# A change to a kernel

A Trainium2 kernel in raw Bass. Each change is traced through the code before it is run; then its result is given, and at the end why.

## The inputs

The reference program's inputs, by name, type and shape:

~~~text
x: float32 [2, 64, 1024]
ctx_4096: float32 [2, 1024, 1024]
L0_xattn_x1_scale: float32 [1]
L0_xattn_x1_zp: float32 [1]
L0_xattn_x2_scale: float32 [1]
L0_xattn_x2_zp: float32 [1]
L0_attn_wq: float32 [1024, 1024]
L0_attn_bq: float32 [1024]
L0_attn_wk: float32 [1024, 256]
L0_attn_bk: float32 [256]
L0_attn_wv: float32 [1024, 256]
L0_attn_bv: float32 [256]
L0_ffn_A: float32 [64, 16, 1024]
L0_ffn_B: float32 [64, 1024, 16]
L0_ffn_Wr: float32 [64, 1024]
L1_xattn_affine_w: float32 [16]
L1_xattn_affine_b: float32 [1]
L1_attn_Wq: float32 [1024, 1024]
L1_attn_Wk: float32 [1024, 256]
L1_attn_Wv: float32 [1024, 256]
L1_attn_Wo: float32 [1024, 1024]
L1_ffn_route_w: float32 [8, 1024]
L1_ffn_A: float32 [8, 16, 1024]
L1_ffn_Bw: float32 [8, 1024, 16]
~~~

## The kernel

This version passes the check below. Parts that the changes do not touch are left out, as marked.

~~~python
from contextlib import ExitStack
import numpy as np
import concourse.bass as bass
from concourse import mybir
F32 = mybir.dt.float32
BF16 = mybir.dt.bfloat16
U32 = mybir.dt.uint32
ALU = mybir.AluOpType
ACT = mybir.ActivationFunctionType
AX = mybir.AxisListType
P = 128
NB = 2
S = 64
D = 1024
KT = D // P
HALF = 512
H, KV, DH = 32, 8, 32
DKV = KV * DH
NPTS = 1024
NN = 16
TILES = NB * NPTS // P
# ... lines 22 to 26 left out
SCALING0 = 2.0
QMAX = 255.0
QMID = 128.0
MAGIC = 12582912.0
# ... lines 31 to 37 stand in the diff
C_ALL = 289
def shape_constants():
    c = np.zeros((P, C_ALL), np.float32)
    c[:, C_ID:C_ID + P] = np.eye(P, dtype=np.float32)
    half = DH // 2
    inv = (1.0 / np.float32(10000.0) ** (np.arange(half, dtype=np.float32) / np.float32(half))).astype(np.float32)
    pos = (np.arange(P) % S).astype(np.float32)
    ang = (pos[:, None] * inv[None, :]).astype(np.float32)
    c[:, C_COS:C_COS + DH] = np.tile(np.cos(ang), (1, 2))
    c[:, C_SIN:C_SIN + DH] = np.concatenate([-np.sin(ang), np.sin(ang)], axis=1)
    c[:, C_MASK:C_MASK + S] = np.where(np.arange(S)[None, :] <= pos[:, None], 0.0, MASKED)
    c[:, C_IOTA:C_IOTA + HI] = np.arange(HI)
    c[:, C_PCOL] = np.arange(P)
    f = np.arange(P) % S
    for b in range(NB):
        for j in range(4):
            c[:, C_SELJ + 4 * b + j] = (np.arange(P) // S == b) & (f % 4 == j)
    c[:, C_SELK:C_SELK + NN] = (f // 4)[:, None] == np.arange(NN)[None, :]
    return c
def build(nc, A, out):
    with ExitStack() as ctx:
        sems = {}
        def sem(name):
            if name not in sems:
                sems[name] = ctx.enter_context(nc.semaphore(name))
            return sems[name]
        def sb(name, shape, dt=F32):
            return ctx.enter_context(nc.sbuf_tensor(name, shape, dt))
        ring = sb("ring", [P, 4 * 2048])
        arc = sb("arc", [P, 8192])
        ard = sb("ard", [P, 8192])
        are = sb("are", [P, 12288])
        x = sb("x", [P, D])
        xn = sb("xn", [P, D])
        xnT = sb("xnT", [P, D])
        bufX = sb("bufX", [P, 2048])
        bufY = sb("bufY", [P, 2048])
        bufZ = sb("bufZ", [P, 1280])
        vsb = sb("vsb", [P, NB, DKV])
        hioh = sb("hioh", [P, TILES * NN, HI], BF16)
        knn_d = sb("knn_d", [P, NPTS])
        knn_rows = sb("knn_rows", [P, 2 * NPTS])
        wrT = sb("wrT", [P, KT, EXPERTS])
# ... lines 81 to 87 stand in the diff
        sden = sb("sden", [P, H])
        v8 = sb("v8", [P, 4, 8])
        idx = sb("idx", [P, TILES, NN], U32)
        lohi = sb("lohi", [P, P], U32)
        lof = sb("lof", [P, P])
        loT = sb("loT", [P, P], BF16)
        rt = sb("rt", [P, 6 * EXPERTS])
        tbl = bufZ[:, 0:192].rearrange("p (t c) -> p t c", t=3)
        tpart = sb("tpart", [P, 3, 64], BF16)
        wsel = sb("wsel", [P, 24])
        veps = sb("veps", [P, 1])
        bperm = sb("bperm", [P, 2 * HALF])
        onesr = bufY[0:1, 1536:1536 + P]
        xout = bufX[:, 0:D]
        ident = cst[:, C_ID:C_ID + P]
        cosb = cst[:, C_COS:C_COS + DH]
        sinb = cst[:, C_SIN:C_SIN + DH]
        maskb = cst[:, C_MASK:C_MASK + S]
# ... lines 106 to 108 left out
        r1, r2, d1, d2, ss = (sc2[:, i:i + 1] for i in range(5))
        dist_ps = ctx.enter_context(nc.psum_tensor("dist_ps", [P, NPTS], F32))
        bank = [dist_ps[:, 0:HALF], dist_ps[:, HALF:NPTS]] + [
            ctx.enter_context(nc.psum_tensor(f"bank{i}", [P, HALF], F32))[:, :] for i in range(2, 8)]
        c2 = arc[:, :].bitcast(BF16).rearrange("p (b k n) -> p b k n", b=NB, k=KT)
        BT = arc[:, :].rearrange("p (c n) -> p c n", c=KT)
        Wo = arc[:, :].rearrange("p (k n) -> p k n", k=KT)
        AT = ard[:, :].rearrange("p (k n) -> p k n", k=KT)
        Wq1 = ard[:, :].rearrange("p (k n) -> p k n", k=KT)
        W0 = are[:, :].rearrange("p (k n) -> p k n", k=KT)
        Wkv1 = are[:, 8192:12288].rearrange("p (k n) -> p k n", k=KT)
# ... lines 120 to 126 left out
        c1T = xnT[:, :].bitcast(BF16).rearrange("p (k b m) -> p k b m", k=KT, b=NB)
        xnTk = xnT[:, :].rearrange("p (k m) -> p k m", k=KT)
# ... lines 129 to 133 left out
        gcopy = [bufZ[:, 256 + HALF * i:256 + HALF * (i + 1)] for i in range(2)]
        masked = [bufX[:, HALF * i:HALF * (i + 1)] for i in range(4)]
# ... lines 136 to 143 left out
        w1T = knn_rows[:, 0:KT * (EXP1 + P)].rearrange("p (k n) -> p k n", k=KT)
        def layer_weights(l):
            if l == 0:
                return (lambda k, h: W0[:, k, h * HALF:(h + 1) * HALF], lambda k: W0[:, k, D:D + DKV],
                        lambda k: W0[:, k, D + DKV:D + 2 * DKV])
            return (lambda k, h: Wq1[:, k, h * HALF:(h + 1) * HALF], lambda k: Wkv1[:, k, 0:DKV],
# ... lines 150 to 157 left out
        def _(sp):
# ... lines 159 to 188 left out
            for i in range(4):
                sp.wait_ge(sem("c2_ready"), 5 + i)
                load(slot[i].rearrange("p (c n) -> p c n", c=2),
                     A["L0_ffn_A"].rearrange("(c k) r d -> (k r) c d", c=KT)[:, 2 * i:2 * i + 2, :], f"ld_a{i}")
# ... lines 193 to 200 left out
            def low_row(b):
# ... lines 202 to 205 left out
                load(LOb[b][0:1, :], lo_scratch[b].rearrange("p n -> (p n)").unsqueeze(0), f"row_done{b}")
# ... lines 207 to 214 left out
            load(Wo, A["L1_attn_Wo"].rearrange("(k p) n -> p k n", p=P), "ld_wo")
# ... lines 216 to 219 left out
        def _(pe):
            mm, tp = nc.tensor.matmul, nc.tensor.transpose
            def dist(t):
                b, u, n4 = t // 8, (t // 4) % 2, t % 4
                if t == 0:
                    pe.wait_ge(sem("ld_knn"), 8 * 16)
                if t:
                    pe.wait_ge(sem("dist_free"), t)
                q = knn_L[:, b, :].rearrange("r (u i n) -> r u n i", u=2, n=4)[:, u, n4, :]
                for h in range(2):
                    m = mm(bank[h][:, :], q, knn_R[:, b, h * HALF:(h + 1) * HALF], start=True, stop=True)
                m.then_inc(sem("dist_ready"), 1)
            def transpose_x(n):
                for h in range(2):
                    pe.wait_ge(sem("xn_ready"), 2 * NORM_OF[n] + h + 1)
                    for k in range(4 * h, 4 * h + 4):
                        m = tp(bank[2 + h][:, (k % 4) * P:(k % 4 + 1) * P], xn[:, k * P:(k + 1) * P], ident)
                    m.then_inc(sem("xnT_filled"), 1)
            def prep(g, bk):
# ... lines 239 to 243 left out
                for q in range(4):
                    if g < 16:
                        k, c = 2 * j + q // 2, q % 2
                        src = slot[s][:, c * D + k * P:c * D + (k + 1) * P]
                    else:
                        o = (g % 2) * HALF + q * P
                        src = permuted[(g - 16) // 2][:, o:o + P]
                    m = tp(bank[bk][:, q * P:(q + 1) * P], src, ident)
                m.then_inc(sem("prep_filled"), 1)
            def preps(first, n, banks):
                for i in range(n):
                    if i >= len(banks):
                        pe.wait_ge(sem("prep_evac"), first + i - len(banks) + 1)
                    prep(first + i, banks[i % len(banks)])
            def qkv(l, at):
                wq, wk, wv = layer_weights(l)
                groups = [(bank[4], lambda k: wq(k, 0), 0, HALF, "q_filled", "ld_wq"),
                          (bank[5], lambda k: wq(k, 1), HALF, HALF, "q_filled", "ld_wq"),
                          (bank[6][:, 0:DKV], wk, D, DKV, "k_filled", "ld_wk"),
                          (bank[7][:, 0:DKV], wv, D + DKV, DKV, "qkv_done", "ld_wv")]
                for g, (o, w, k0, n, filled, loaded) in enumerate(groups):
                    if l == 0:
                        mm(o, onesr[:, :], bias[:, k0:k0 + n], start=True, stop=False)
                    pe.wait_ge(sem(loaded), 16 * (l + 1))
                    for k in range(KT):
                        if (g, k) in at:
                            dist(at[g, k])
                        m = mm(o, xnTk[:, k, :], w(k), start=(l == 1 and k == 0), stop=(k == KT - 1))
                    m.then_inc(sem(filled), 1)
# ... lines 273 to 278 stand in the diff
                    pe.wait_ge(sem("ld_wr"), 16)
                    for k in range(KT):
                        m = tp(bank[4][:, k * EXPERTS:(k + 1) * EXPERTS], wrraw[:, k * P:(k + 1) * P],
                               ident[0:EXPERTS, 0:EXPERTS])
                    m.then_inc(sem("wrT_filled"), 1)
                    dist(7)
                    preps(*prep_a)
                    pe.wait_ge(sem("prep_evac"), prep_a[0] + prep_a[1])
                pe.wait_ge(sem("rope_done"), 3 * (l + 1))
                for h in range(2):
                    for c in range(4):
                        m = tp(bank[2 + h][:, c * P:(c + 1) * P], bufX[:, (4 * h + c) * P:(4 * h + c + 1) * P], ident)
                    m.then_inc(sem("qT_filled"), 1)
                for a in range(2):
                    m = tp(bank[6][:, a * P:(a + 1) * P], bufX[:, D + a * P:D + (a + 1) * P], ident)
                m.then_inc(sem("kT_filled"), 1)
                pe.wait_ge(sem("qkT_ready"), 3 * (l + 1))
                def scores(r):
                    for a in range(2):
                        for j in range(4):
                            for b in range(NB):
                                m = mm(bank[2 + r][S * b:S * b + S, (4 * a + j) * S:(4 * a + j + 1) * S],
                                       qT[32 * r:32 * r + 32, 4 * a + j, S * b:S * b + S],
                                       kTt[32 * r:32 * r + 32, a, S * b:S * b + S], start=True, stop=True)
                    m.then_inc(sem("scores_filled"), 1)
                def probs_transposed(r):
                    pe.wait_ge(sem("probs_ready"), 4 * l + r + 1)
                    for c in range(4):
                        m = tp(bank[2 + r][:, c * P:(c + 1) * P], bufY[:, r * HALF + c * P:r * HALF + (c + 1) * P], ident)
                    m.then_inc(sem("PT_filled"), 1)
                for r in range(3):
                    scores(r)
                if l == 0:
                    scores(3)
                    dist(8)
                    pe.wait_ge(sem("v_ready"), 4)
                    preps(*prep_b)
                    dist(9)
# ... lines 317 to 322 left out
                for r in range(4):
                    if r < 3:
                        probs_transposed(r + 1)
                    pe.wait_ge(sem("PT_ready"), 4 * l + r + 1)
                    for c in range(4):
                        g = 4 * (c // 2) + r
# ... lines 329 to 345 stand in the diff
                    for h in range(2):
                        m = mm(bank[4 + 2 * b + h][:, :], c1T[:, k, b, :], c2[:, b, k, h * HALF:(h + 1) * HALF],
                               start=(k == 0), stop=(k == KT - 1))
                if i % 4 == 3:
                    m.then_inc(sem("xattn0_filled"), 1)
            dist(2)
            transpose_x(1)
            pe.wait_ge(sem("xnT_ready"), 6)
# ... lines 354 to 360 stand in the diff
            pe.wait_ge(sem("xnT_ready"), 8)
            for k in range(KT):
                m = mm(bank[6][:, 0:EXPERTS], xnTk[:, k, :], wrT[:, k, :], start=(k == 0), stop=(k == KT - 1))
            m.then_inc(sem("route_filled"), 1)
            for h in range(2):
                for k in range(KT):
                    if k == 2:
                        dist(11 + h)
                    m = mm(bank[4 + h][:, :], xnTk[:, k, :], AT[:, k, h * HALF:(h + 1) * HALF],
                           start=(k == 0), stop=(k == KT - 1))
# ... lines 371 to 377 stand in the diff
                for c in range(4):
                    m = tp(bank[2 + h][:, c * P:(c + 1) * P], xn[:, (4 * h + c) * P:(4 * h + c + 1) * P], ident)
                m.then_inc(sem("hgT_filled"), 1)
# ... lines 381 to 388 stand in the diff
            pe.wait_ge(sem("lo_ready"), 2)
            tp(bank[0][:, P:2 * P], lof[:, :], ident).then_inc(sem("loT_filled"), 1)
            pe.wait_ge(sem("ld_f1"), 48)
            for h in range(2):
                for k in range(4):
                    m = tp(bank[2 + h][:, k * P:(k + 1) * P], a1raw[:, (4 * h + k) * P:(4 * h + k + 1) * P], ident)
                m.then_inc(sem("f1_filled"), 1)
            for h in range(2):
                pe.wait_ge(sem("perm_ready"), 9)
                for i in range(4):
                    m = tp(bank[4 + h][:, i * P:(i + 1) * P], permuted[8][:, (4 * h + i) * P:(4 * h + i + 1) * P], ident)
# ... lines 400 to 402 left out
            for hi in range(HI):
                m = mm(bank[6][:, 8 * hi:8 * hi + 8], xn[:, hi * LO:(hi + 1) * LO], wsel[:, 16:24], start=True, stop=True)
            m.then_inc(sem("table_filled"), 1)
            for k in range(KT):
                m = tp(bank[7][:, k * EXP1:(k + 1) * EXP1], rwraw[:, k * P:(k + 1) * P], ident[0:EXP1, 0:EXP1])
# ... lines 408 to 410 left out
            for g in range(TILES):
# ... lines 412 to 414 left out
                if g >= 4:
                    pe.wait_ge(sem("gather_copied") if g % 2 else sem("gather_masked"), g // 2 - 1)
                for kk in range(NN):
                    blk = (g % 8) * NN + kk
                    for part in range(3):
# ... lines 420 to 446 stand in the diff
            for k in range(KT):
                m = mm(bank[6][:, 0:EXP1 + P], xnTk[:, k, :], w1T[:, k, :], start=(k == 0), stop=(k == KT - 1))
            m.then_inc(sem("h1_filled"), 1)
            pe.wait_ge(sem("wh_ready"), 1)
            tp(bank[7][:, 0:P], xn[:, 0:P], ident).then_inc(sem("whT_filled"), 1)
            pe.wait_ge(sem("whT_ready"), 1)
            for h in range(2):
                mm(bank[4 + h][:, :], xnTk[:, 0, :], BT1[:, h * HALF:(h + 1) * HALF], start=True, stop=True)\
                    .then_inc(sem("ffn1_filled"), 1)
        @block.scalar
        def _(act):
            cp = nc.scalar.copy
# ... lines 459 to 462 left out
            def permute(u):
# ... lines 464 to 469 left out
                cp(permuted[u].rearrange("p (i k r) -> p i k r", i=8, k=8), src).then_inc(sem("perm_ready"), 1)
            def evac_preps(first, n, banks):
                for i in range(n):
                    g, bk = first + i, banks[i % len(banks)]
                    act.wait_ge(sem("prep_filled"), g + 1)
                    s, j = (g // 4) % 4, g % 4
                    if g < 16:
                        dst = AT[:, 2 * j:2 * j + 2, 256 * s:256 * s + 256]
                        src = bank[bk][:, :].rearrange("p (k n) -> p k n", k=2)
                    else:
                        dst = BT[:, 2 * s + j // 2, (j % 2) * HALF:(j % 2 + 1) * HALF]
                        src = bank[bk][:, :]
                    cp(dst, src).then_inc(sem("prep_evac"), 1)
            def attention(l, prep_a, prep_b):
                if prep_a:
                    act.wait_ge(sem("wrT_filled"), 1)
                    cp(wrT[:, :, :].rearrange("p k e -> p (k e)"), bank[4][:, :]).then_inc(sem("wrT_ready"), 1)
                    evac_preps(*prep_a)
                act.wait_ge(sem("qkv_done"), l + 1)
                for b in range(NB):
                    for dup in range(2):
                        cp(vsb[S * dup:S * dup + S, b, :], bank[7][S * b:S * b + S, 0:DKV]).then_inc(sem("v_ready"), 1)
                for h in range(2):
                    act.wait_ge(sem("qT_filled"), 2 * l + h + 1)
                    cp(bufZ[:, h * HALF:(h + 1) * HALF], bank[2 + h][:, :]).then_inc(sem("qkT_ready"), 1)
                act.wait_ge(sem("kT_filled"), l + 1)
                cp(bufZ[:, D:D + 2 * P], bank[6][:, 0:2 * P]).then_inc(sem("qkT_ready"), 1)
                def exponentials(r):
                    act.wait_ge(sem("scores_shifted"), 4 * l + r + 1)
                    p = bufY[:, r * HALF:(r + 1) * HALF]
                    nc.scalar.activation(p, p, ACT.Exp, scale=ATTN_SCALE).then_inc(sem("probs_ready"), 1)
                def evac_probs(r):
                    act.wait_ge(sem("PT_filled"), 4 * l + r + 1)
                    cp(bufX[:, r * HALF:(r + 1) * HALF], bank[2 + r][:, :]).then_inc(sem("PT_ready"), 1)
                exponentials(0)
                exponentials(1)
                if l == 0:
                    exponentials(2)
                    exponentials(3)
                    evac_preps(*prep_b)
                    for r in range(4):
                        evac_probs(r)
                else:
                    for r in range(2):
                        evac_probs(r)
                        exponentials(2 + r)
                    evac_probs(2)
                    evac_probs(3)
# ... lines 518 to 520 left out
            for i, n in enumerate(("L0_xattn_x1_scale", "L0_xattn_x1_zp", "L0_xattn_x2_scale", "L0_xattn_x2_zp")):
# ... lines 522 to 525 left out
            for n, (o, w) in (("L0_attn_bq", (0, D)), ("L0_attn_bk", (D, DKV)), ("L0_attn_bv", (D + DKV, DKV))):
                load(bufY[0:1, o:o + w], A[n].unsqueeze(0), "ld_bias")
# ... lines 528 to 531 left out
            for h in range(2):
                act.wait_ge(sem("xnT_filled"), h + 1)
                for b in range(NB):
                    src = bank[2 + h][:, :].rearrange("p (k m) -> p k m", k=4)[:, :, S * b:S * b + S]
                    cp(c1T[:, 4 * h:4 * h + 4, b, S * b:S * b + S], src).then_inc(sem("xnT_ready"), 1)
            for i in range(2, 8):
                scale_ctx(i)
            for b in range(NB):
                act.wait_ge(sem("xattn0_filled"), b + 1)
                o, s = S * b, S * (1 - b)
                for h in range(2):
                    nc.scalar.activation(bufX[o:o + S, h * HALF:(h + 1) * HALF], bank[4 + 2 * b + h][s:s + S, :],
                                         ACT.Copy, scale=sc2[s:s + S, 2:3]).then_inc(sem("colsum_ready"), 1)
            act.wait_ge(sem("xattn0_filled"), 2)
            def evac_stage(n):
                for h in range(2):
                    act.wait_ge(sem("xnT_filled"), 2 * n + h + 1)
                    cp(xnT[:, h * HALF:(h + 1) * HALF], bank[2 + h][:, :]).then_inc(sem("xnT_ready"), 1)
            evac_stage(1)
# ... lines 551 to 557 stand in the diff
            act.wait_ge(sem("route_top"), 1)
            nc.scalar.activation(rt[:, 256:320], rt[:, 0:64], ACT.Exp, bias=rstd[:, 2:3]).then_inc(sem("route_exp"), 1)
            for u in range(4, 8):
                permute(u)
            evac_preps(24, 8, (2, 3))
            for h in range(2):
                act.wait_ge(sem("hgT_filled"), h + 1)
                cp(xnT[:, h * HALF:(h + 1) * HALF], bank[2 + h][:, :]).then_inc(sem("hgT_ready"), 1)
# ... lines 566 to 569 left out
            cp(loT[:, :], bank[0][:, P:2 * P]).then_inc(sem("loT_ready"), 1)
            act.wait_ge(sem("dist_ready"), TILES)
            for h in range(2):
                act.wait_ge(sem("f1_filled"), h + 1)
                cp(w1T[:, 4 * h:4 * h + 4, EXP1:EXP1 + P], bank[2 + h][:, :].rearrange("p (k n) -> p k n", k=4))\
                    .then_inc(sem("f1_evac"), 1)
            act.wait_ge(sem("tile_done"), TILES)
            for h in range(2):
                act.wait_ge(sem("f1_filled"), h + 3)
# ... lines 579 to 585 stand in the diff
                cp(gcopy[p % 2], bank[3 + 2 * (p % 2)][:, :]).then_inc(sem("gather_copied"), 1)
            evac_stage(3)
# ... lines 588 to 594 stand in the diff
        @block.vector
        def _(dve):
            v = nc.vector
            chain = [0]
            def link(ins):
                chain[0] += 1
                ins.then_inc(sem("dve_chain"), 1)
# ... lines 602 to 609 stand in the diff
                for h in range(2):
                    c = slice(h * HALF, (h + 1) * HALF)
                    ins = v.tensor_scalar(xn[:, c], x[:, c], mv[:, 0:1], rstd[:, 0:1], ALU.subtract, ALU.mult)
                    if n:
                        ins.then_inc(sem("xn_ready"), 1)
                return ins
# ... lines 616 to 635 left out
            def high_parts(b):
                ib = idx[:, 8 * b:8 * b + 8, :].rearrange("p t k -> p (t k)")
                link(v.tensor_scalar(lohi[:, :], ib, 7, None, ALU.logical_shift_right))
                link(v.tensor_tensor(hioh[:, P * b:P * b + P, :], lohi[:, :].unsqueeze(2).to_broadcast([P, P, HI]),
                                     iota8.unsqueeze(1).to_broadcast([P, P, HI]), ALU.is_equal))
            def onehot(q):
                b, c = q // 4, q % 4
                dve.wait_ge(sem("lo_bcast"), q + 1)
                a = LOb[b][:, 4096 * c:4096 * c + 4096]
                v.tensor_scalar(a, a, pcol, None, ALU.is_equal).then_inc(sem("onehot_ready"), 1)
            def round_ctx(i):
                dve.wait_ge(sem("ctx_scaled"), i + 1)
                v.tensor_scalar(slot[i % 4], slot[i % 4], QMAX, MAGIC, ALU.min, ALU.add).then_inc(sem("ctx_rounded"), 1)
            def rope(src, lo, g):
                hd, nr = DH // 2, src.shape[1] // (g * DH)
                ps = src.rearrange("p (r j d) -> p r j d", j=g, d=DH)
                flat, prod = bufX[:, lo:lo + nr * g * DH], bufZ[:, lo:lo + nr * g * DH]
                dst = flat.rearrange("p (j r d) -> p r j d", j=g, d=DH)
                a = prod.rearrange("p (j r d) -> p r j d", j=g, d=DH)
                def table(t, w):
                    return t.unsqueeze(1).unsqueeze(1).to_broadcast([P, nr, g, w])
                v.tensor_tensor(a, ps, table(cosb, DH), ALU.mult)
                v.tensor_tensor(dst[:, :, :, 0:hd], ps[:, :, :, hd:DH], table(sinb[:, 0:hd], hd), ALU.mult)
                link(v.tensor_tensor(dst[:, :, :, hd:DH], ps[:, :, :, 0:hd], table(sinb[:, hd:DH], hd), ALU.mult))
                v.tensor_tensor(flat, flat, prod, ALU.add).then_inc(sem("rope_done"), 1)
            def attention(l, mid, late):
                for h in range(2):
                    dve.wait_ge(sem("q_filled"), 2 * l + h + 1)
                    rope(bank[4 + h], h * HALF, 4)
                    for t in mid[h]:
                        neighbours(t)
                dve.wait_ge(sem("k_filled"), l + 1)
                rope(bank[6][:, 0:DKV], D, 1)
                for t in mid[2]:
                    neighbours(t)
                smv = smx[:, :].rearrange("p (a r j) -> p r a j", a=2, r=4)
                sdv = sden[:, :].rearrange("p (a r j) -> p r a j", a=2, r=4)
                for r in range(4):
                    dve.wait_ge(sem("scores_filled"), 4 * l + r + 1)
                    ps = bank[2 + r][:, :].rearrange("p (c m) -> p c m", c=8)
                    pd = bufY[:, r * HALF:(r + 1) * HALF].rearrange("p (c m) -> p c m", c=8)
                    mx = rt[:, 8 * r:8 * r + 8]
                    if l:
                        link(v.tensor_tensor(pd, ps, maskb.unsqueeze(1).to_broadcast([P, 8, S]), ALU.add))
                        ps = pd
                    link(v.tensor_reduce(mx, ps, AX.X, ALU.max))
                    v.tensor_tensor(pd, ps, mx.unsqueeze(2).to_broadcast([P, 8, S]), ALU.subtract)\
                        .then_inc(sem("scores_shifted"), 1)
                if late:
                    neighbours(late[0])
                    low_parts(0)
                    high_parts(0)
                for r in range(4):
                    dve.wait_ge(sem("probs_ready"), 4 * l + r + 1)
                    ins = v.tensor_reduce(sdv[:, r], bufY[:, r * HALF:(r + 1) * HALF].rearrange("p (a j m) -> p a j m", a=2, j=4),
                                          AX.X, ALU.add)
                link(ins)
# ... lines 693 to 708 stand in the diff
            link(v.tensor_scalar(pts[:, 2, :], left[:, 2, :], -0.5, None, ALU.mult))
            link(v.tensor_copy(ptp[:, 0], pts[:, :, :]))
            link(v.tensor_tensor(left[:, :, :], pts[:, :, :], ptp[:, 0], ALU.subtract))
            link(v.tensor_copy(ptp[:, 1], left[:, :, :]))
# ... lines 713 to 716 left out
            def quantiser():
                dve.wait_ge(sem("ld_scal"), 64)
                v.reciprocal(sc2[:, 0:1], s1).then_inc(sem("scal_ready"), 1)
                v.reciprocal(sc2[:, 1:2], s2).then_inc(sem("scal_ready"), 1)
                v.tensor_scalar(sc2[:, 2:3], z1, -1.0, QMID, ALU.mult, ALU.add).then_inc(sem("scal_ready"), 1)
                v.tensor_scalar(sc2[:, 3:4], z2, -1.0, QMID, ALU.mult, ALU.add).then_inc(sem("scal_ready"), 1)
                v.tensor_tensor(sc2[:, 4:5], s1, s2, ALU.mult).then_inc(sem("scal_ready"), 1)
                dve.wait_ge(sem("scal_ready"), 5)
            dve.wait_ge(sem("ld_x"), 16)
            statistics(0)
            link(statistics(1))
            link(normalise(0, quantiser))
            link(v.tensor_scalar(xn[:, :], xn[:, :], r1, z1, ALU.mult, ALU.add))
# ... lines 730 to 740 stand in the diff
            link(v.tensor_tensor(wsel[:, 0:16], cst[:, C_SELK:C_SELK + NN], scal[:, 4:20], ALU.mult))
# ... lines 742 to 750 stand in the diff
                for h in range(2):
                    dve.wait_ge(sem("colsum_ready"), 2 * b + h + 1)
                    ins = v.scalar_tensor_tensor(out=bufX[o:o + S, D + h * HALF:D + (h + 1) * HALF],
                                                 in0=bank[4 + 2 * b + h][o:o + S, :], scalar=sc2[o:o + S, 7:8],
                                                 in1=bufX[o:o + S, h * HALF:(h + 1) * HALF], op0=ALU.add, op1=ALU.add)
                    if b:
                        link(ins)
                        xs = x[:, h * HALF:(h + 1) * HALF]
                        link(v.scalar_tensor_tensor(out=xs, in0=bufX[:, D + h * HALF:D + (h + 1) * HALF], scalar=ss,
                                                    in1=xs, op0=ALU.mult, op1=ALU.add))
                        ins = statistics(h)
            link(ins)
# ... lines 763 to 773 stand in the diff
            link(v.tensor_copy(s, bank[6][:, 0:EXPERTS]))
            link(v.max(v8[:, 2, :], s))
            link(v.match_replace(s1_, v8[:, 2, :], s, LOWEST))
            v.tensor_scalar(rstd[:, 2:3], v8[:, 2, 0:1], -1.0, None, ALU.mult).then_inc(sem("route_top"), 1)
# ... lines 778 to 782 left out
            link(v.tensor_tensor(G, ex, sel, ALU.mult))
            link(v.tensor_reduce(sc2[:, 9:10], G, AX.X, ALU.add))
            link(v.reciprocal(sc2[:, 10:11], sc2[:, 9:10]))
            link(v.tensor_scalar(sc2[:, 11:12], sc2[:, 10:11], SCALING0, None, ALU.mult))
            for h in range(2):
# ... lines 788 to 790 left out
                v.tensor_tensor(xn[:, h * HALF:(h + 1) * HALF].rearrange("p (e r) -> p e r", r=RANK),
                                bank[4 + h][:, :].rearrange("p (e r) -> p e r", r=RANK),
                                G[:, 32 * h:32 * h + 32].unsqueeze(2).to_broadcast([P, 32, RANK]), ALU.mult)\
# ... lines 794 to 798 left out
            for h in range(2):
                dve.wait_ge(sem("ffn0_filled"), h + 1)
                xv = x[:, :].rearrange("p (q i) -> p i q", i=8)[:, 4 * h:4 * h + 4, :]
                ins = v.scalar_tensor_tensor(out=xv, in0=bank[6 + h][:, :].rearrange("p (i q) -> p i q", i=4),
                                             scalar=sc2[:, 11:12], in1=xv, op0=ALU.mult, op1=ALU.add)
                link(ins)
                ins = statistics(h, xv)
                if h == 0:
                    onehot(0)
# ... lines 808 to 813 stand in the diff
            link(v.tensor_copy(tpart[:, 0, :], tbl[:, 0, :]))
            link(v.tensor_tensor(tbl[:, 1, :], tbl[:, 0, :], tpart[:, 0, :], ALU.subtract))
# ... lines 816 to 843 stand in the diff
                xs = x[:, h * HALF:(h + 1) * HALF]
                ins = v.scalar_tensor_tensor(out=xs, in0=bank[h][:, :], scalar=scal[:, 20:21], in1=xs, op0=ALU.add, op1=ALU.add)
                link(ins)
# ... lines 847 to 857 stand in the diff
            dve.wait_ge(sem("h1_filled"), 1)
            lg = rt[:, 0:8]
            link(v.tensor_copy(lg, bank[6][:, 0:EXP1]))
            link(v.max(v8[:, 2, :], lg))
            link(v.max_index(idx[:, 0, 0:8], v8[:, 2, :], lg))
            link(v.tensor_copy(rt[:, 8:9], idx[:, 0, 0:1]))
            link(v.tensor_scalar(rt[:, 16:24], iota8, rt[:, 8:9], v8[:, 2, 0:1], ALU.is_equal, ALU.mult))
            dve.wait_ge(sem("xnT_ready"), 12)
            v.tensor_tensor(xn[:, 0:P].rearrange("p (e r) -> p e r", r=RANK),
                            bank[6][:, EXP1:EXP1 + P].rearrange("p (e r) -> p e r", r=RANK),
                            rt[:, 16:24].unsqueeze(2).to_broadcast([P, EXP1, RANK]), ALU.mult).then_inc(sem("wh_ready"), 1)
            xo = xout.rearrange("p (q i) -> p i q", i=8)
            for h in range(2):
                dve.wait_ge(sem("ffn1_filled"), h + 1)
                xv = x[:, :].rearrange("p (q i) -> p i q", i=8)[:, 4 * h:4 * h + 4, :]
                v.tensor_tensor(xo[:, 4 * h:4 * h + 4, :], bank[4 + h][:, :].rearrange("p (i q) -> p i q", i=4), xv, ALU.add)\
                    .then_inc(sem("out_ready"), 1)
        @block.gpsimd
        def _(pool):
# ... lines 877 to 882 left out
            def power(n):
                pool.wait_ge(sem("stats_ready"), n + 1)
                g.tensor_scalar(veps[:, :], mv[:, 1:2], EPS, None, ALU.add).then_inc(sem("veps_ready"), 1)
                pool.wait_ge(sem("veps_ready"), n + 1)
                g.tensor_tensor(rstd[:, 0:1], veps[:, :], rstd[:, 1:2], ALU.pow).then_inc(sem("rstd_ready"), 1)
            def broadcast_low(q):
                b, c = q // 4, q % 4
                pool.wait_ge(sem(f"row_done{b}"), 16)
                a = LOb[b][:, 4096 * c:4096 * c + 4096]
                g.partition_broadcast(a, a[0:1, :], P).then_inc(sem("lo_bcast"), 1)
            power(0)
            for i in range(8):
                pool.wait_ge(sem("ctx_rounded"), i + 1)
                b, kp = i // 4, i % 4
                g.tensor_scalar(c2[:, b, 2 * kp:2 * kp + 2, :].rearrange("p k n -> p (k n)"), slot[i % 4], 1.0,
                                -(MAGIC + QMID), ALU.mult, ALU.add).then_inc(sem("c2_ready"), 1)
            power(1)
            power(2)
# ... lines 901 to 907 stand in the diff
                    pool.wait_ge(sem("gather_done"), 2 * p - 2)
                g.tensor_tensor(masked[2 + p % 2].rearrange("p (k j h) -> p k j h", k=NN, j=4),
# ... lines 910 to 917 stand in the diff
        "L0_attn_wq", "L0_attn_bq", "L0_attn_wk", "L0_attn_bk", "L0_attn_wv", "L0_attn_bv",
        "L0_ffn_A", "L0_ffn_B", "L0_ffn_Wr", "L1_xattn_affine_w", "L1_xattn_affine_b",
        "L1_attn_Wq", "L1_attn_Wk", "L1_attn_Wv", "L1_attn_Wo", "L1_ffn_route_w", "L1_ffn_A", "L1_ffn_Bw"]
def kernel(**inputs):
# ... lines 922 to 929 left out
    out = nc.dram_tensor("out", (NB, S, D), F32, kind="ExternalOutput").ap()
# ... lines 931 to 933 left out
~~~

## The check

Each version is built for the chip and then run in the instruction-level simulator with its race detector on. The run must end, and the outputs must be finite and agree with the reference within bounds. A version can fail by a data race, a semaphore race, a deadlock, NaN or inf, wrong values, a read of memory that it has not written, or a refusal by the build. The simulator fills memory that was never written with NaN and refuses most reads of bytes that still belong to an earlier tile.

## Change 1, to the kernel above

~~~diff
--- before.py
+++ after.py
@@ -31,7 +31,7 @@
 EPS = 1e-5
 ATTN_SCALE = float(1.0 / np.sqrt(np.float32(DH)))
 LOWEST = -3.0e38
-ONEHOT_AT = {1: 2, 2: 3, 3: 4, 4: 5, 5: 6, 6: 7}
+ONEHOT_AT = {0: 3, 2: 4, 3: 5, 4: 6, 5: 7}
 MASKED = -1.0e30
 NORM_OF = (0, 1, 2, 4, 5)
 C_ID, C_COS, C_SIN, C_MASK, C_IOTA, C_PCOL, C_SELJ, C_SELK = 0, 128, 160, 192, 256, 264, 265, 273
@@ -81,7 +81,7 @@
         cst = sb("cst", [P, C_ALL])
         scal = sb("scal", [P, 24])
         sc2 = sb("sc2", [P, 16])
-        stats = sb("stats", [P, 2, 6])
+        stats = sb("stats", [P, 4, 6])
         mv = sb("mv", [P, 2])
         rstd = sb("rstd", [P, 3])
         smx = sb("smx", [P, H])
@@ -273,6 +273,12 @@
             def transpose_low(b):
                 pe.wait_ge(sem("lo_ready"), b + 1)
                 tp(bank[7][:, P:2 * P], lof[:, :], ident).then_inc(sem("loT_filled"), 1)
+            def transpose_heads(n):
+                pe.wait_ge(sem("heads_ready"), n + 1)
+                for i in range(4):
+                    c = 4 * (i // 2) + 2 * n + i % 2
+                    m = tp(bank[2 + n][:, i * P:(i + 1) * P], xn[:, c * P:(c + 1) * P], ident)
+                m.then_inc(sem("oT_filled"), 1)
             def attention(l, at, prep_a, prep_b):
                 qkv(l, at)
                 if prep_a:
@@ -329,17 +335,20 @@
                         o = (2 * g + c % 2) * DH
                         for dup in range(2):
                             for b in range(NB):
-                                m = mm(bank[6 + dup][S * b:S * b + S, o:o + DH],
+                                m = mm(bank[6 - 2 * (r // 2) + dup][S * b:S * b + S, o:o + DH],
                                        PT[S * dup:S * dup + S, r, c, S * b:S * b + S],
                                        vsb[S * dup:S * dup + S, b, g * DH:(g + 1) * DH], start=True, stop=True)
-                m.then_inc(sem("attn_filled"), 1)
+                    if r % 2:
+                        m.then_inc(sem("attn_filled"), 1)
+                    if l and r == 2:
+                        transpose_heads(0)
             pe.wait_ge(sem("ld_cst"), 16)
             dist(0)
             transpose_x(0)
             pe.wait_ge(sem("xnT_ready"), 4)
             for i in range(8):
                 b = i // 4
-                if i == 4:
+                if i == 2:
                     dist(1)
                 pe.wait_ge(sem("c2_ready"), i + 1)
                 for k in range(2 * (i % 4), 2 * (i % 4) + 2):
@@ -354,7 +363,7 @@
             pe.wait_ge(sem("ld_bias"), 48)
             attention(0, {(0, 1): 3, (0, 6): 4, (1, 1): 5, (2, 1): 6}, (0, 8, (2, 3)), (8, 8, (6, 7)))
             dist(10)
-            preps(16, 8, (2, 3, 4, 5))
+            preps(16, 8, (2, 3))
             pe.wait_ge(sem("prep_evac"), 24)
             transpose_x(2)
             transpose_low(0)
@@ -371,7 +380,6 @@
                 m.then_inc(sem("h0_filled"), 1)
             dist(13)
             preps(24, 8, (2, 3))
-            dist(14)
             pe.wait_ge(sem("prep_evac"), 32)
             pe.wait_ge(sem("hg_ready"), 2)
             for h in range(2):
@@ -381,8 +389,8 @@
             pe.wait_ge(sem("hgT_ready"), 2)
             for h in range(2):
                 for c in range(KT):
-                    if h == 0 and c == 3:
-                        dist(15)
+                    if h == 0 and c in (0, 7):
+                        dist(14 if c == 0 else 15)
                     m = mm(bank[6 + h][:, :], xnTk[:, c, :], BT[:, c, h * HALF:(h + 1) * HALF],
                            start=(c == 0), stop=(c == KT - 1))
                 m.then_inc(sem("ffn0_filled"), 1)
@@ -420,27 +428,24 @@
                         m = mm(bank[2 + g % 4][:, kk * 32:(kk + 1) * 32], LOb[b][:, blk * P:(blk + 1) * P],
                                tpart[:, part, 32 * b:32 * b + 32], start=(part == 0), stop=(part == 2))
                 m.then_inc(sem("gather_filled"), 1)
-            pe.wait_ge(sem("gather_done"), TILES)
             R = bufY[:, 0:D].rearrange("p (u j m) -> p u j m", u=2, j=4)
-            for j in range(4):
-                for u in range(2):
+            for u in range(2):
+                pe.wait_ge(sem("gather_done"), TILES if u else TILES - 3)
+                for j in range(4):
                     m = tp(bank[j // 2][:, (j % 2) * 256 + u * P:(j % 2) * 256 + (u + 1) * P], R[:, u, j, :], ident)
-                if j % 2:
-                    m.then_inc(sem("mixed_filled"), 1)
+                    if u and j % 2:
+                        m.then_inc(sem("mixed_filled"), 1)
             transpose_x(3)
             pe.wait_ge(sem("xnT_ready"), 10)
             attention(1, {}, None, None)
-            pe.wait_ge(sem("heads_ready"), 1)
-            for h in range(2):
-                for c in range(4):
-                    m = tp(bank[2 + h][:, c * P:(c + 1) * P], xn[:, (4 * h + c) * P:(4 * h + c + 1) * P], ident)
-                m.then_inc(sem("oT_filled"), 1)
+            transpose_heads(1)
             pe.wait_ge(sem("ld_wo"), 16)
-            pe.wait_ge(sem("oT_ready"), 2)
-            for h in range(2):
-                for c in range(KT):
-                    m = mm(bank[4 + h][:, :], xnTk[:, c, :], Wo[:, c, h * HALF:(h + 1) * HALF],
-                           start=(c == 0), stop=(c == KT - 1))
+            for h in range(2):
+                for i, c in enumerate((0, 1, 4, 5, 2, 3, 6, 7)):
+                    if h == 0 and i % 4 == 0:
+                        pe.wait_ge(sem("oT_ready"), i // 4 + 1)
+                    m = mm(bank[6 + h][:, :], xnTk[:, c, :], Wo[:, c, h * HALF:(h + 1) * HALF],
+                           start=(i == 0), stop=(i == KT - 1))
                 m.then_inc(sem("wo_filled"), 1)
             transpose_x(4)
             pe.wait_ge(sem("xnT_ready"), 12)
@@ -551,7 +556,7 @@
             attention(0, (0, 8, (2, 3)), (8, 8, (6, 7)))
             for u in range(4):
                 permute(u)
-            evac_preps(16, 8, (2, 3, 4, 5))
+            evac_preps(16, 8, (2, 3))
             evac_stage(2)
             act.wait_ge(sem("loT_filled"), 1)
             cp(loT[:, :], bank[7][:, P:2 * P]).then_inc(sem("loT_ready"), 1)
@@ -579,7 +584,7 @@
                 cp(BT1[:, h * HALF:(h + 1) * HALF], bank[4 + h][:, :]).then_inc(sem("f1_evac"), 1)
             act.wait_ge(sem("f1_filled"), 5)
             cp(w1T[:, :, 0:EXP1], bank[7][:, 0:KT * EXP1].rearrange("p (k n) -> p k n", k=KT)).then_inc(sem("f1_evac"), 1)
-            for p in range(TILES // 2):
+            for p in range(TILES // 2 - 1):
                 act.wait_ge(sem("gather_filled"), 2 * p + 2)
                 if p >= 2:
                     act.wait_ge(sem("pool_masked"), p - 1)
@@ -588,7 +593,8 @@
             attention(1, None, None)
             for h in range(2):
                 act.wait_ge(sem("oT_filled"), h + 1)
-                cp(xnT[:, h * HALF:(h + 1) * HALF], bank[2 + h][:, :]).then_inc(sem("oT_ready"), 1)
+                cp(xnT[:, :].rearrange("p (a n m) -> p n a m", a=2, n=2)[:, h],
+                   bank[2 + h][:, :].rearrange("p (a m) -> p a m", a=2)).then_inc(sem("oT_ready"), 1)
             evac_stage(4)
             act.wait_ge(sem("whT_filled"), 1)
             cp(xnTk[:, 0, :], bank[7][:, 0:P]).then_inc(sem("whT_ready"), 1)
@@ -602,8 +608,8 @@
                 dve.wait_ge(sem("dve_chain"), chain[0])
             def statistics(h, view=None):
                 return v.bn_stats(stats[:, h, :], x[:, h * HALF:(h + 1) * HALF] if view is None else view)
-            def normalise(n, meanwhile=None):
-                v.bn_aggr(mv[:, :], stats[:, :, :]).then_inc(sem("stats_ready"), 1)
+            def normalise(n, meanwhile=None, parts=2):
+                v.bn_aggr(mv[:, :], stats[:, 0:parts, :]).then_inc(sem("stats_ready"), 1)
                 if meanwhile:
                     meanwhile()
                 dve.wait_ge(sem("rstd_ready"), n + 1)
@@ -693,16 +699,25 @@
                 link(v.reciprocal(smx[:, :], sden[:, :]))
                 for t in late[1:]:
                     neighbours(t)
-                dve.wait_ge(sem("attn_filled"), l + 1)
-                rd = smx[:, :].rearrange("p (g u) -> p g u", u=2)
-                ov = xn[:, :].rearrange("p (g u d) -> p g u d", g=16, u=2)
-                for u in range(2):
-                    ins = v.tensor_tensor(ov[:, :, u, :], bank[6 + u][:, :].rearrange("p (g d) -> p g d", g=16),
-                                          rd[:, :, u].unsqueeze(2).to_broadcast([P, 16, DH]), ALU.mult)
-                return ins
-            def add_to_x(first, last=False):
-                ins = v.tensor_tensor(x[:, :], x[:, :], first, ALU.add)
-                link(ins)
+                for n in range(2):
+                    dve.wait_ge(sem("attn_filled"), 2 * l + n + 1)
+                    rd = smx[:, :].rearrange("p (a n g u) -> p n a g u", a=2, n=2, g=4)[:, n]
+                    ov = xn[:, :].rearrange("p (a n g u d) -> p n a g u d", a=2, n=2, g=4, u=2)[:, n]
+                    for u in range(2):
+                        b = bank[6 - 2 * n + u].rearrange("p (a n g d) -> p n a g d", a=2, n=2, g=4)[:, n]
+                        for a in range(2):
+                            ins = v.tensor_tensor(ov[:, a, :, u, :], b[:, a], rd[:, a, :, u].unsqueeze(2).to_broadcast([P, 4, DH]),
+                                                  ALU.mult)
+                    if l:
+                        ins.then_inc(sem("heads_ready"), 1)
+                    else:
+                        link(ins)
+                        xs, xh = (t[:, :].rearrange("p (a n m) -> p n a m", a=2, n=2)[:, n] for t in (x, xn))
+                        link(v.tensor_tensor(xs, xs, xh, ALU.add))
+                        for a in range(2):
+                            ins = v.bn_stats(stats[:, 2 * n + a, :], xs[:, a])
+                if l == 0:
+                    link(ins)
             dve.wait_ge(sem("ld_xy"), 32)
             link(v.tensor_tensor(left[:, 0:2, :], pts[:, 0:2, :], pts[:, 0:2, :], ALU.mult))
             link(v.tensor_tensor(left[:, 2, :], left[:, 0, :], left[:, 1, :], ALU.add))
@@ -730,11 +745,17 @@
             link(v.tensor_scalar(xn[:, :], xn[:, :], 0.0, QMAX, ALU.max, ALU.min))
             v.tensor_scalar(xn[:, :], xn[:, :], MAGIC, MAGIC + QMID, ALU.add, ALU.subtract).then_inc(sem("xn_ready"), 2)
             dve.wait_ge(sem("xn_ready"), 2)
+            def sums():
+                link(v.tensor_reduce(sc2[:, 5:6], xn[:, :], AX.X, ALU.add))
+                link(v.scalar_tensor_tensor(out=sc2[:, 6:7], in0=d1, scalar=float(D), in1=sc2[:, 5:6], op0=ALU.mult, op1=ALU.add))
+                link(v.tensor_tensor(sc2[:, 7:8], sc2[:, 6:7], d2, ALU.mult))
             between = {2: (nearest, 0), 3: (next_nearest, 0), 4: (nearest, 1), 5: (next_nearest, 1)}
             for i in range(8):
                 if i in between:
                     step, t = between[i]
                     step(t)
+                if i == 6:
+                    sums()
                 round_ctx(i)
             dve.wait_ge(sem("ld_cst"), 16)
             dve.wait_ge(sem("ld_affine"), 32)
@@ -742,9 +763,6 @@
             link(v.tensor_reduce(sc2[:, 8:9], wsel[:, 0:16], AX.X, ALU.add))
             v.tensor_scalar(wsel[:, 16:24], cst[:, C_SELJ:C_SELJ + 8], sc2[:, 8:9], None, ALU.mult)\
                 .then_inc(sem("wsel_ready"), 1)
-            link(v.tensor_reduce(sc2[:, 5:6], xn[:, :], AX.X, ALU.add))
-            link(v.scalar_tensor_tensor(out=sc2[:, 6:7], in0=d1, scalar=float(D), in1=sc2[:, 5:6], op0=ALU.mult, op1=ALU.add))
-            link(v.tensor_tensor(sc2[:, 7:8], sc2[:, 6:7], d2, ALU.mult))
             for b in range(NB):
                 dve.wait_ge(sem("xattn0_filled"), b + 1)
                 o = S * b
@@ -763,11 +781,8 @@
             normalise(1)
             for t in (2, 3, 4):
                 neighbours(t)
-            link(attention(0, [[5], [6], [7]], [8, 9]))
-            add_to_x(xn[:, :])
-            statistics(0)
-            link(statistics(1))
-            normalise(2)
+            attention(0, [[5], [6], [7]], [8, 9])
+            normalise(2, parts=4)
             neighbours(10)
             s, s1_, s2_, sel, ex, G = (rt[:, 64 * i:64 * i + 64] for i in range(6))
             dve.wait_ge(sem("route_filled"), 1)
@@ -808,6 +823,8 @@
                     high_parts(1)
             link(ins)
             normalise(3)
+            onehot(1)
+            onehot(2)
             dve.wait_ge(sem("table_filled"), 1)
             link(v.tensor_copy(tbl[:, 0, :].rearrange("p (m h) -> p m h", m=8),
                                bank[6][:, 0:64].rearrange("p (h m) -> p m h", m=8)))
@@ -816,28 +833,29 @@
             link(v.tensor_copy(tpart[:, 1, :], tbl[:, 1, :]))
             link(v.tensor_tensor(tbl[:, 2, :], tbl[:, 1, :], tpart[:, 1, :], ALU.subtract))
             v.tensor_copy(tpart[:, 2, :], tbl[:, 2, :]).then_inc(sem("table_ready"), 1)
-            onehot(1)
             R = bufY[:, 0:D].rearrange("p (u j b m) -> p u b j m", u=2, j=4, b=NB)
             def fold(g):
                 b, u, n4 = g // 8, (g // 4) % 2, g % 4
                 v.tensor_reduce(R[:, u, b, :, n4 * NN:(n4 + 1) * NN].rearrange("p j k -> p k j"),
                                 masked[2 * (g % 2) + g // 2 % 2].rearrange("p (k j h) -> p k j h", k=NN, j=4),
                                 AX.X, ALU.add).then_inc(sem("gather_done"), 1)
-            for p in range(TILES // 2):
-                g = 2 * p
-                if p in ONEHOT_AT:
-                    onehot(ONEHOT_AT[p])
+            def mask(g, to):
                 dve.wait_ge(sem("gather_filled"), g + 1)
-                v.tensor_tensor(masked[p % 2].rearrange("p (k j h) -> p k j h", k=NN, j=4),
+                v.tensor_tensor(masked[to].rearrange("p (k j h) -> p k j h", k=NN, j=4),
                                 bank[2 + g % 4][:, :].rearrange("p (k j h) -> p k j h", k=NN, j=4),
                                 hioh[:, g * NN:(g + 1) * NN, :].unsqueeze(2).to_broadcast([P, NN, 4, HI]), ALU.mult)\
                     .then_inc(sem("gather_masked"), 1)
+            for p in range(TILES // 2):
+                if p in ONEHOT_AT:
+                    onehot(ONEHOT_AT[p])
+                mask(2 * p, p % 2)
                 if p:
                     dve.wait_ge(sem("pool_masked"), p)
-                    fold(g - 1)
+                    fold(2 * p - 1)
                 dve.wait_ge(sem("gather_masked"), p + 1)
-                fold(g)
-            dve.wait_ge(sem("pool_masked"), TILES // 2)
+                fold(2 * p)
+            mask(TILES - 1, 3)
+            dve.wait_ge(sem("gather_masked"), TILES // 2 + 1)
             fold(TILES - 1)
             for h in range(2):
                 dve.wait_ge(sem("mixed_filled"), h + 1)
@@ -847,11 +865,11 @@
                 ins = statistics(h)
             link(ins)
             normalise(4)
-            attention(1, [[], [], []], []).then_inc(sem("heads_ready"), 1)
+            attention(1, [[], [], []], [])
             for h in range(2):
                 dve.wait_ge(sem("wo_filled"), h + 1)
                 xs = x[:, h * HALF:(h + 1) * HALF]
-                link(v.tensor_tensor(xs, bank[4 + h][:, :], xs, ALU.add))
+                link(v.tensor_tensor(xs, bank[6 + h][:, :], xs, ALU.add))
                 ins = statistics(h)
             link(ins)
             normalise(5)
@@ -901,7 +919,9 @@
             for q in range(4):
                 broadcast_low(q)
             power(3)
-            for p in range(TILES // 2):
+            broadcast_low(4)
+            broadcast_low(5)
+            for p in range(TILES // 2 - 1):
                 gr = 2 * p + 1
                 pool.wait_ge(sem("gather_copied"), p + 1)
                 if p >= 2:
@@ -910,8 +930,8 @@
                                 gcopy[p % 2].rearrange("p (k j h) -> p k j h", k=NN, j=4),
                                 hioh[:, gr * NN:(gr + 1) * NN, :].unsqueeze(2).to_broadcast([P, NN, 4, HI]), ALU.mult)\
                     .then_inc(sem("pool_masked"), 1)
-                if p < 4:
-                    broadcast_low(4 + p)
+                if p < 2:
+                    broadcast_low(6 + p)
             power(4)
             power(5)
 _INS = ["x", "ctx_4096", "L0_xattn_x1_scale", "L0_xattn_x1_zp", "L0_xattn_x2_scale", "L0_xattn_x2_zp",
~~~

### Trace

1. The hunks, in order.
   - `ONEHOT_AT`: one-hot chunks 1 and 2 leave the table, and the rest move earlier (LOb, `lo_bcast`, `onehot_ready`).
   - `stats`: [P,2,6] becomes [P,4,6].
   - `transpose_heads(n)`: new on PE; xn to bank 2+n, with `heads_ready` and `oT_filled`.
   - Attention product: the output bank becomes `6 - 2 * (r // 2) + dup`; `attn_filled` fires twice per layer; layer 1 calls `transpose_heads(0)` after r=2.
   - `dist(1)` moves to i==2.
   - `preps(16, 8, ...)` and its evacuation: banks (2,3) only.
   - `dist(14)` and `dist(15)` move into the FFN loop.
   - Mixing transposes: u outermost, first wait `TILES - 3`.
   - Wo product: banks 6,7 and a new chunk order.
   - ACT: the gather loop has 7 trips, and the oT evacuation is strided.
   - DVE: `normalise` takes `parts`; heads are normalised in two halves; `sums` moves earlier; onehot 1,2 come earlier; `mask` also serves tile 15.
   - Pool: broadcasts 4,5 come earlier; the loop has 7 trips.

2. One-hots. Tile g reads columns `blk * P` with `blk = (g % 8) * NN + kk`, so chunk q serves tiles 2q and 2q+1. DVE runs onehot 0, then 1 and 2 after `normalise(3)`, 3 at p=0, 4 at p=2, 5 at p=3, 6 at p=4 and 7 at p=5. Every q from 0 to 7 occurs once. The order matches `lo_bcast` q+1: Pool issues 0..3 before `power(3)`, 4 and 5 after it, and 6 and 7 at trips 0 and 1. Could onehot(1) wait on a broadcast behind DVE's own work? No; broadcasts 0..3 precede `power(3)`, which DVE has already passed in `normalise(3)`. The placement of LOb is left out, but the row load into `LOb[b][0:1, :]` already overwrites the whole row before any broadcast, so earlier whole-buffer readers must already be finished by then.

3. `stats`. For layer 0, `bn_stats(stats[:, 2 * n + a, :], xs[:, a])` fills four slots of 256 elements, and `normalise(2, parts=4)` reads four. Other calls read two slots, which `statistics` fills. This closes.

4. Attention banks. Scores use `bank[2 + r]`, that is 2..5. Transposed probabilities use the same: `tp(bank[2 + r][:, c * P:(c + 1) * P], ...)`, read on ACT by `cp(bufX[:, r * HALF:(r + 1) * HALF], bank[2 + r][:, :])`. The product used 6 and 7 on every trip. Now r=0,1 give 6+dup, and r=2,3 give 4+dup, that is banks 4 and 5. Are banks 4 and 5 free at r=2?

5. The PE loop by hand, layer 0.
   - r=0: `probs_transposed(1)` into bank 3, wait `PT_ready` 1, product into 6 and 7.
   - r=1: `probs_transposed(2)` into bank 4, wait `PT_ready` 2, product into 6 and 7, `attn_filled` becomes 1.
   - r=2: `probs_transposed(3)` into bank 5 raises `PT_filled` to 4; PE then waits `PT_ready` 3 and issues the product into banks 4 and 5.
   - r=3: no transpose; wait `PT_ready` 4; product into 4 and 5.

6. Bank 4 at r=2: `PT_ready` 3 is raised by `evac_probs(2)`, the copy that reads bank 4. The rope read of banks 4 and 5 ended at `rope_done` 3. Bank 4 closes.

7. Bank 5 at r=2: the reader is `evac_probs(3)`, which raises `PT_ready` to 4. The PE has waited only for 3. With dup=1, the write goes to bank 5 rows S*b.., columns o=(2g+c%2)*32 with g=4*(c//2)+2: o = 128, 160, 384, 416. ACT's `evac_probs(3)` reads all 512 columns of bank 5 after `PT_filled` 4, which PE raised just before these products. No other wait stands between: the lines from `for r in range(4)` through the product are printed, and the inner loops hold no wait. The PE write and the ACT read are unordered, and their columns overlap.

8. Does ACT's timing hide it? In layer 0 ACT runs the four evacuations back to back, so `evac_probs(3)` starts about when `PT_ready` reaches 3, the same event that releases the PE. In layer 1 `evac_probs(2)` and `evac_probs(3)` are also adjacent. So in both layers the two accesses tend to coincide. The Trainium skill's PSUM page says two engines on one bank and quadrant at once raise `PSUM_COLLISION` and that hardware does not arbitrate. If the PE wrote first, the probabilities in columns 128..191 and 384..447 would be replaced as well.

9. Remaining attention work. DVE reads banks 6,7 for n=0 after `attn_filled` 2l+1 while PE writes 4,5, so those are disjoint. The view `(a n g d)` puts 64 columns per KV head with a=c//2, n=r//2, matching o. `transpose_heads(0)` in layer 1 needs `heads_ready` 1, which DVE raises from `attn_filled` 3, already signalled at r=1: no cycle. It writes bank 2, evacuated at `PT_ready` 5. Its chunks 0,1,4,5 are what DVE wrote in xn for n=0. ACT puts them back into chunks 0,1,4,5 of xnT through `(a n m)`, and Wo waits for `oT_ready` 1, then 2 before chunks 2,3,6,7. Banks 6,7 for Wo were read before `heads_ready` 1.

10. `preps` on (2,3): counts stay 8 on both engines, and the bank 4,5 users after it wait through `transpose_x(2)` behind DVE's heads. `dist(1)` at i==2 waits `dist_free` 1; DVE's `next_nearest(0)` at i==3 depends on no PE product after `dist(0)`. The bodies of those two steps are left out, but no cycle shows.

11. Gather tail. `mask(15, 3)` reads bank 5 and writes masked[3], whose previous reader, fold(11), is covered by DVE's wait for `gather_masked` 8 at p=7. `gather_masked` totals 9 and the final wait is 9. `pool_masked` totals 7 and its largest wait is 7. PE waits `gather_copied` up to 6 at g=15, with 7 available. Folds run in tile order, so `gather_done` 13 covers tiles 0..12, which includes all u=0 tiles (0..3, 8..11). DVE's later folds write R columns 512 and up, disjoint from u=0. `mixed_filled` rises at u=1, j=1 and j=3, after each bank is complete.

12. `sums` moves ahead of `round_ctx(6)`; xn is complete by `xn_ready` 2, and `sc2` columns 5..7 are read only later.

13. Weighing. The only fault found is bank 5 at r=2 in both layers: the PE product is issued after a wait for `PT_ready` 4l+3 when its reader ends at 4l+4. It is met first in layer 0. No wait orders the pair on any schedule, so the race detector is expected to report it before wrong values reach the outputs. Deadlock was not found. The forecast is a data race on PSUM bank 5 between the attention product and ACT's copy of the fourth probability transpose.

Verdict before the run: it fails with a data race (chance of passing: 4 in 100).

### Result

The version failed with a data race.

~~~text
PsumBankConflict: PSUM bank conflict (core 0): Activation READ(bank5) and the earlier PE WRITE(bank5) both use PSUM bank 5, partitions 0-31, and nothing orders them: the earlier instruction is PE instruction #309 and engine Activation is only synchronized with PE instructions through #298.
Prior Instruction I-493 :  PE Matmult out=[dt.float32@bank5_set+384:[[512, 64], [1, 32]]] in=[dt.float32@vsb_set+32960:[[512, 64], [1, 32]], dt.float32@bufX_set+132352:[[2048, 64], [1, 64]]] start_tensor_calc=True stop_tensor_calc=True tile_size=(64, 64) tile_position=(64, 0) 
Current Instruction I-1903 : ACT TensorCopy wait:S[PT_filled]>=4 out=[dt.float32@bufX_set+1536:[[2048, 128], [1, 512]]] in=[dt.float32@bank5_set:[[512, 128], [1, 512]]]  update:S[PT_ready]++1
~~~

## Trying a fix

Step 7 found it: the layer 0 product of r=2, c=2, dup=1 writes `bank5_set+384`, while `evac_probs(3)`, released by `PT_filled` 4, reads all 512 columns. At r=2 the PE must wait for `PT_ready` 4l+4, in both layers.

~~~diff
--- before.py
+++ after.py
@@ -330,5 +330,5 @@
                     if r < 3:
                         probs_transposed(r + 1)
-                    pe.wait_ge(sem("PT_ready"), 4 * l + r + 1)
+                    pe.wait_ge(sem("PT_ready"), 4 * l + (r + 1 if r < 2 else 4))
                     for c in range(4):
                         g = 4 * (c // 2) + r
~~~

The r=2 product now follows the copies of banks 4 and 5. No cycle arises: `probs_transposed(3)` is issued before that wait, and ACT reaches `evac_probs(3)` without any product of r=2. Splits, banks and counts of the change stay. What remains is a second fault that the first hid, mainly the earlier one-hots and broadcasts, whose buffer placement is left out; the printed counts close. Chance of passing: 85 in 100.

The patched version passed the check.

The pass confirms the ordering in both layers and shows no second fault; the patched version was not run on a chip. The patch cures the fault and keeps the banks and halves. Its cause asks too much with "At r=2 the PE must wait": only dup=1 writes bank 5. The dup=0 products, on bank 4, need just 4l+3, so their overlap with `evac_probs(3)` is given up; a second wait before the first dup=1 product would do, though with `dup` inside the loop over `c` that wait still holds the dup=0 products of c=1 to 3, unless the loops are swapped.

## Why change 1 failed

The deciding rule, from the message, is that accesses by two engines to one bank and partitions must be ordered. Before the change, `bank[6 + dup]` kept every head product out of the banks that still held transposed probabilities.

A chip is exposed too: the Trainium skill's PSUM page reports `PSUM_COLLISION` and wrong reads for an overlapping TensorE write and ScalarE read. Also, a write landing first replaces probabilities.

The trace in hindsight. Step 7 decided it: "The PE has waited only for 3", while the reader raises 4. Steps 5 and 7 hold.

Step 1 is wrong in two descriptions, neither of which bears on the verdict. Chunk 1 was never in `ONEHOT_AT` (it had its own `onehot(1)` call), so only chunk 2 leaves the table; and `dist(15)` was already in the FFN loop and only moves from c=3 to c=7.

Step 2's remark that earlier LOb readers "must already be finished" leans on left-out placement, and step 10's "no cycle shows" on left-out bodies of `nearest` and `next_nearest`. The failing run stopped before any one-hot, so it could not settle the first, but the PE had passed `dist(1)` to reach layer 0's attention, which bears out the second. The patched version passed with both edits in place. Layer 1's same race, named in step 8, was never reached unmended; the patched version covers it with the same line.

To carry over. When a matmul output moves to banks that another engine is still evacuating in the same loop, check on each trip that the wait already made covers the evacuation of every bank written, not only the bank whose data is consumed.
